# A change to a kernel

A Trainium2 kernel in Tile for eight cores. Each change is traced through the code before it is run; then its result is given, and at the end why.

## The inputs

From the reference program:

~~~python
kernel_name = 'mk_flamingo_gated_d2_seqx_r8_84c07f'
~~~

The reference program's inputs, by name, type and shape, before any split over the cores:

~~~text
x: bfloat16 [8, 256, 128]
ctx_1024: bfloat16 [8, 256, 128]
g_xattn: bfloat16 [2]
g_ffn: bfloat16 [2]
L0_xattn_WK: bfloat16 [128, 128]
L0_xattn_WQ: bfloat16 [128, 128]
L0_xattn_WV: bfloat16 [128, 128]
L0_ffn_clip_x: bfloat16 [1]
L0_ffn_clip_down: bfloat16 [1]
L0_ffn_w_gate: bfloat16 [352, 128]
L0_ffn_w_up: bfloat16 [352, 128]
L0_ffn_w_down: bfloat16 [128, 352]
L1_xattn_Wq: bfloat16 [128, 128]
L1_xattn_bq: bfloat16 [128]
L1_xattn_Wk: bfloat16 [128, 128]
L1_xattn_bk: bfloat16 [128]
L1_xattn_Wv: bfloat16 [128, 128]
L1_xattn_bv: bfloat16 [128]
L1_xattn_We: bfloat16 [128, 128]
L1_xattn_be: bfloat16 [128]
L1_ffn_gate_w: bfloat16 [128, 8]
L1_ffn_gate_b: bfloat16 [8]
L1_ffn_w1: bfloat16 [8, 128, 512]
L1_ffn_b1: bfloat16 [8, 512]
L1_ffn_w2: bfloat16 [8, 512, 128]
L1_ffn_b2: bfloat16 [8, 128]
~~~

## The kernel

This version passes the check below.

~~~python
from contextlib import ExitStack
import concourse.bass as bass
import concourse.bass_isa as bass_isa
from concourse import mybir
A = mybir.AluOpType
F = mybir.ActivationFunctionType
X = mybir.AxisListType.X
f32 = mybir.dt.float32
bf = mybir.dt.bfloat16
f16 = mybir.dt.float16
R16 = 1536.0
LIMIT = 60.0 ** 2 / 160
EXPSET = "natural_log_exp_and_others"
def input_shard_spec():
    b = (("core_a", "core_b", "hbm"), None, None)
    return {"x": b, "ctx_1024": b}
def kernel(tc, ins, outs):
    nc = tc.nc
    out = outs[0]
    P = 128
    D = 128
    V_, S_, T_, G_ = nc.vector, nc.scalar, nc.tensor, nc.gpsimd
    with tc.sbuf_pool(name="c", bufs=1) as cp, tc.psum_pool(name="ps", bufs=1) as pp, tc.manual_schedule(), ExitStack() as late:
        _n = [0]
        def sb(shape, dt=f32, name=None):
            _n[0] += 1
            return cp.tile(shape, dt, name=name or f"s{_n[0]}", tag=f"t{_n[0]}")
        def big(shape, dt=f32):
            _n[0] += 1
            return pp.tile(shape, dt, name=f"b{_n[0]}", tag="big", bufs=2)
        def small(shape, dt=f32):
            _n[0] += 1
            return sp_[0].tile(shape, dt, name=f"m{_n[0]}", tag="small", bufs=len(sp_) + 2)
        wz = sb([P, 512], bf, "wz")
        nc.vector.memset(wz[:], 0.0)
        early = ExitStack()
        sp_ = [early.enter_context(tc.psum_pool(name="ps1", bufs=1))]
        pwarm = sp_[0].tile([P, 512], f32, name="pwarm", tag="warm", bufs=1)
        def warm(*cols):
            for n in cols:
                T_.matmul(pwarm[:, 0:n], lhsT=wz[:, 0:P], rhs=wz[:, 0:n], start=True, stop=True)
        def load(eng, shape, src, dt=bf, name=None):
            t = sb(shape, dt, name)
            eng.dma_start(out=t[:], in_=src)
            return t
        def tr(dst, src, idn):
            T_.transpose(out=dst, in_=src, identity=idn)
        def mm(o, l, r, start=True, stop=True):
            T_.matmul(o, lhsT=l, rhs=r, start=start, stop=stop)
        g1 = sb([P, 8], f32, "g1")
        g2 = sb([P, 8], f32, "g2")
        ev = [sb([P, 8, D], bf, f"ev{t}") for t in range(2)]
        XY = mybir.AxisListType.XY
        sy, sc_ = nc.sync, nc.scalar
        x = load(sy, [P, 2, D], ins["x"][0].rearrange("(t p) d -> p t d", p=P), name="x")
        ctx = load(sc_, [P, 2, D], ins["ctx_1024"][0].rearrange("(t p) d -> p t d", p=P), name="ctx")
        wq = load(sy, [P, D], ins["L0_xattn_WQ"][:, :], name="wq")
        wk = load(sc_, [P, D], ins["L0_xattn_WK"][:, :], name="wk")
        S_.preload_act_table_set(EXPSET)
        cv = sb([P, 6], bf, "cv")
        wg = sb([P, 3, D], bf, "wg")
        wu = sb([P, 3, D], bf, "wu")
        wd = sb([P, 384], bf, "wd")
        V_.memset(wg[96:128, 2, :], 0.0)
        V_.memset(wu[96:128, 2, :], 0.0)
        V_.memset(wd[:, 352:384], 0.0)
        wv = load(sy, [P, D], ins["L0_xattn_WV"][:, :], name="wv")
        def small_load(j):
            k, n, o = (("g_xattn", 2, 0), ("g_ffn", 2, 2), ("L0_ffn_clip_x", 1, 4), ("L0_ffn_clip_down", 1, 5))[j]
            G_.dma_start(out=cv[:, o:o + n], in_=ins[k][:].unsqueeze(0).broadcast_to([P, n]))
        for w, k in ((wg, "L0_ffn_w_gate"), (wu, "L0_ffn_w_up")):
            sy.dma_start(out=w[:, 0:2, :], in_=ins[k][0:256].rearrange("(c p) d -> p c d", p=P))
            sy.dma_start(out=w[0:96, 2, :], in_=ins[k][256:352])
        sy.dma_start(out=wd[:, 0:352], in_=ins["L0_ffn_w_down"][:, :])
        w1 = sb([P, 8, 512], bf, "w1")
        w2 = sb([P, 8, 4, D], bf, "w2")
        def w1_load(hh):
            e = slice(hh * 4, hh * 4 + 4)
            sy.dma_start(out=w1[:, e, :], in_=ins["L1_ffn_w1"][e].rearrange("e d h -> d e h"))
        def w2_load(hh):
            e = slice(hh * 4, hh * 4 + 4)
            sy.dma_start(out=w2[:, e, :, :], in_=ins["L1_ffn_w2"][e].rearrange("e (p c) d -> p e c d", c=4))
        w1_load(0)
        b1 = load(sy, [1, 4096], ins["L1_ffn_b1"][:, :].flatten().unsqueeze(0))
        wk1 = load(sy, [P, D], ins["L1_xattn_Wk"][:, :])
        wq1 = load(sy, [P, D], ins["L1_xattn_Wq"][:, :])
        rows = sb([1, 384], bf, "rows")
        sy.dma_start(out=rows[:, 256:384], in_=ins["L1_xattn_bq"][:].unsqueeze(0))
        bqk = sb([P, 1], bf, "bqk")
        sy.dma_start(out=bqk[:, 0:1], in_=ins["L1_xattn_bq"][:].unsqueeze(1))
        w1_load(1)
        wv1 = load(sy, [P, D], ins["L1_xattn_Wv"][:, :])
        sy.dma_start(out=rows[:, 0:128], in_=ins["L1_xattn_bv"][:].unsqueeze(0))
        w2_load(0)
        w2_load(1)
        we1 = load(sy, [P, D], ins["L1_xattn_We"][:, :])
        sy.dma_start(out=rows[:, 128:256], in_=ins["L1_xattn_be"][:].unsqueeze(0))
        gw = load(sy, [P, 8], ins["L1_ffn_gate_w"][:, :])
        gbb = load(sy, [P, 8], ins["L1_ffn_gate_b"][:].unsqueeze(0).broadcast_to([P, 8]))
        b2 = load(sy, [8, D], ins["L1_ffn_b2"][:, :])
        ident = sb([P, P], bf, "ident")
        identf = sb([P, P], f32, "identf")
        for i in (ident, identf):
            G_.memset(i[:], 0.0)
            G_.affine_select(out=i[:], in_=i[:], pattern=[[-1, P]], compare_op=A.not_equal, fill=1.0, base=0, channel_multiplier=1)
        identh = sb([P, P], f16, "identh")
        V_.tensor_copy(out=identh[:], in_=ident[:])
        small_load(0)
        mask = sb([P, 256], bf, "mask")
        G_.memset(mask[:], 0.0)
        G_.affine_select(out=mask[:, 128:256], in_=mask[:, 128:256], pattern=[[-1, P]], compare_op=A.is_ge, fill=-1e30, base=0, channel_multiplier=1)
        maskT = sb([P, 256], bf, "maskT")
        G_.memset(maskT[:], 0.0)
        G_.affine_select(out=maskT[:, 128:256], in_=maskT[:, 128:256], pattern=[[1, P]], compare_op=A.is_ge, fill=-1e30, base=0, channel_multiplier=-1)
        for j in range(1, 4):
            small_load(j)
        eps = sb([P, 1], f32, "eps")
        V_.memset(eps[:], 1e-5)
        ones = sb([P, P], bf, "ones")
        V_.memset(ones[:], 1.0)
        nhalf = sb([P, 1], f32, "nhalf")
        V_.memset(nhalf[:], -0.5)
        rep = sb([P, 2, 8], f32, "rep")
        V_.memset(rep[:], 3e38)
        posw = sb([1, P], bf, "posw")
        V_.memset(posw[:], 1.0 / 128)
        ve = sb([P, 2, 16, 9], bf, "ve")
        G_.memset(ve[:], 1.0)
        V0 = sb([P, 2, 129], f32, "V0")
        V_.memset(V0[:, :, 128:129], 1.0)
        km = sb([P, 16, 256], bf, "km")
        def km_ones(r, h0):
            G_.tensor_copy(out=km[r:r + 64, h0:h0 + 8, :], in_=ident[r:r + 64, r:r + 8].unsqueeze(2).broadcast_to([64, 8, 256]))
        V_.memset(km[0:64, 0:8, :], 0.0)
        km_ones(64, 0)
        qA = [sb([P, P], bf) for t in range(2)]
        qB = [sb([P, P], bf) for t in range(2)]
        mpad = sb([P, P], bf, "mpad")
        blk = sb([P, 16], bf, "blk")
        V_.tensor_reduce(out=blk[:], in_=ident[:].rearrange("p (h e) -> p h e", h=16), axis=X, op=A.max)
        dumr = sb([P, 1], f32, "dumr")
        G_.partition_all_reduce(dumr[:], nhalf[:], 128, bass_isa.ReduceOp.max)
        cen = sb([P, P], bf, "cen")
        V_.tensor_scalar_add(out=cen[:], in0=ident[:], scalar1=-1.0 / 128)
        def ln_stats(src, mv):
            st = sb([P, 6], f32)
            V_.bn_stats(out=st[:], in_=src)
            V_.bn_aggr(out=mv, in_=st[:])
        def ln_rs(var, rs):
            l = sb([P, 2], f32)
            n = var.shape[1]
            S_.activation(l[:, 0:n], var, F.Ln, bias=eps[:, 0:1])
            S_.activation(rs, l[:, 0:n], F.Exp, scale=-0.5)
        def ln_pool(var, rs):
            l = sb([P, 1], f32)
            G_.tensor_tensor(out=l[:], in0=var, in1=eps[:, 0:1], op=A.add)
            G_.tensor_tensor(out=rs, in0=l[:], in1=nhalf[:, 0:1], op=A.pow)
        def ln_out(dst, src, mv, rs):
            V_.tensor_scalar(out=dst, in0=src, scalar1=mv[:, 0:1], scalar2=rs, op0=A.subtract, op1=A.mult)
        TS = [slice(0, P), slice(P, 256)]
        warm(512, 512, 512, 512, 512, 128)
        pT = small([P, 256], bf)
        for t in range(2):
            tr(pT[:, TS[t]], ctx[:, t, :], ident[:])
        warm(256)
        pW = small([P, P], bf)
        tr(pW[:], wk[:], ident[:])
        mv0 = sb([P, 2, 2], f32, "mv0")
        st = [sb([P, 6], f32) for t in range(2)]
        for t in range(2):
            V_.bn_stats(out=st[t][:], in_=x[:, t, :])
        for t in range(2):
            V_.bn_aggr(out=mv0[:, t, :], in_=st[t][:])
        ctxT = sb([P, 256], bf, "ctxT")
        V_.tensor_copy(out=ctxT[:], in_=pT[:])
        rs0 = sb([P, 2], f32, "rs0")
        ln_rs(mv0[:, :, 1], rs0[:])
        wkT = sb([P, P], f32, "wkT")
        V_.tensor_copy(out=wkT[:], in_=pW[:])
        pQ = small([P, 256])
        mm(pQ[:], wq[:], ctxT[:])
        pV = big([P, 2, D])
        for t in range(2):
            mm(pV[:, t, :], ctxT[:, TS[t]], wv[:])
        ST = big([P, 2, 512])
        mm(ST[:, 0, 0:128], ident[:], maskT[:, 128:256], True, False)
        mm(ST[:, 1, 0:256], ident[:], maskT[:], True, False)
        warm(256)
        xh = [sb([P, D], f32) for t in range(2)]
        for t in range(2):
            ln_out(xh[t][:], x[:, t, :], mv0[:, t, :], rs0[:, t:t + 1])
        QT = sb([P, 256], f32, "QT")
        S_.mul(out=QT[:], in_=pQ[:], mul=1.0 / 128 ** 0.5)
        pX = [small([P, P]), small([P, P])]
        pG = small([P, 256])
        tr(pX[0][:], xh[0][:], identf[:])
        mm(pG[:], wkT[:], QT[:])
        tr(pX[1][:], xh[1][:], identf[:])
        class QW:
            def __init__(self, w):
                self.w = w
                self.am, self.s, self.inv = (sb([P, 3], f32) for _ in range(3))
                self.t16 = [sb([P, D], f16) for _ in range(3)]
                self.wi = [sb([P, D], bf) for _ in range(3)]
            def absmax(self):
                V_.tensor_reduce(out=self.am[:], in_=self.w[:], axis=X, op=A.max, apply_absolute_value=True)
            def scales(self):
                V_.tensor_scalar(out=self.s[:], in0=self.am[:], scalar1=1e-30, scalar2=1.0 / 127, op0=A.max, op1=A.mult)
                V_.reciprocal(out=self.inv[:], in_=self.s[:])
            def round(self):
                for c in range(3):
                    S_.activation(self.t16[c][:], self.w[:, c, :], F.Copy, scale=self.inv[:, c:c + 1], bias=R16)
            def ints(self):
                for c in range(3):
                    V_.tensor_scalar_add(out=self.wi[c][:], in0=self.t16[c][:], scalar1=-R16)
            def turn(self):
                self.pw = small([P, 384], bf)
                for c in range(3):
                    tr(self.pw[:, c * P:(c + 1) * P], self.wi[c][:], ident[:])
        qg, qu = QW(wg), QW(wu)
        qg.absmax()
        xhT = sb([P, 256], f32, "xhT")
        for t in range(2):
            V_.tensor_copy(out=xhT[:, TS[t]], in_=pX[t][:])
        GT = sb([P, 256], f32, "GT")
        S_.copy(out=GT[:], in_=pG[:])
        S = [small([P, 256]) for t in range(2)]
        mm(S[0][:, 0:128], ident[:], mask[:, 128:256], True, False)
        mm(S[1][:], ident[:], mask[:], True, False)
        warm(128)
        mm(S[0][:, 0:128], GT[:, TS[0]], xhT[:, TS[0]], False, True)
        mm(S[1][:], GT[:, TS[1]], xhT[:], False, True)
        mm(ST[:, 0, 0:128], xhT[:, TS[0]], GT[:, TS[0]], False, False)
        mm(ST[:, 1, 0:128], xhT[:, TS[0]], GT[:, TS[1]], False, False)
        mm(ST[:, 1, 128:256], xhT[:, TS[1]], GT[:, TS[1]], False, False)
        ex = sb([P, 6], f32, "ex")
        cr = sb([P, 6], f32, "cr")
        th = sb([P, 4], f32, "th")
        S_.activation(ex[:, 0:4], cv[:, 0:4], F.Exp, scale=2.0)
        V_.tensor_scalar_add(out=cr[:, 0:4], in0=ex[:, 0:4], scalar1=1.0)
        V_.reciprocal(out=cr[:, 0:4], in_=cr[:, 0:4])
        V_.tensor_scalar(out=th[:], in0=cr[:, 0:4], scalar1=-2.0, scalar2=1.0, op0=A.mult, op1=A.add)
        S_.activation(V0[:, :, 0:128], pV[:], F.Copy, scale=th[:, 0:1])
        mx = [sb([P, 1], f32) for t in range(2)]
        PT = [sb([P, (t + 1) * P], f32) for t in range(2)]
        dg = [sb([P, P], bf) for t in range(2)]
        for t in range(2):
            V_.reduce_max(out=mx[t][:], in_=S[t][:, 0:(t + 1) * P], axis=X)
        for t in range(2):
            V_.tensor_scalar(out=dg[t][:], in0=ident[:], scalar1=mx[t][:], scalar2=-1.0, op0=A.mult, op1=A.mult)
        warm(128)
        for t in range(2):
            w = t + 1
            mm(ST[:, t, 0:w * P], ones[:], dg[t][:].unsqueeze(1).broadcast_to([P, w, P]), False, True)
        for t in range(2):
            S_.activation(PT[t][:], ST[:, t, 0:(t + 1) * P], F.Exp)
        w1p = sb([P, 8, 4, P], bf, "w1p")
        def w1mm(e):
            pb = big([P, 2, 512])
            for i in range(2):
                mm(pb[:, i, :], cen[:], w1[:, e + i, :], True, False)
            for i in range(2):
                mm(pb[:, i, :], posw[:], b1[:, (e + i) * 512:(e + i + 1) * 512], False, True)
            return pb
        def w1copy(e, pb):
            S_.copy(out=w1p[:, e:e + 2, :, :], in_=pb[:].rearrange("q e (p c) -> q e c p", c=4))
        pb0 = w1mm(0)
        w1copy(0, pb0)
        qg.scales()
        qu.absmax()
        S_.activation(ex[:, 4:6], cv[:, 4:6], F.Exp, scale=-1.0)
        bqs = sb([1, P], bf, "bqs")
        V_.tensor_scalar_mul(out=bqs[:], in0=rows[:, 256:384], scalar1=1.0 / 32 ** 0.5)
        O = [small([P, 129]) for t in range(2)]
        mm(O[0][:], PT[0][:], V0[:, 0, :])
        mm(O[1][:], PT[1][:, 0:128], V0[:, 0, :], True, False)
        mm(O[1][:], PT[1][:, 128:256], V0[:, 1, :], False, True)
        pb2_ = w1mm(2)
        qg.round()
        qu.scales()
        qu.round()
        dam, dsc, dinv = (sb([P, 1], f32) for _ in range(3))
        V_.tensor_reduce(out=dam[:], in_=wd[:], axis=X, op=A.max, apply_absolute_value=True)
        rr = [sb([P, 1], f32) for t in range(2)]
        x1 = [sb([P, D], f32) for t in range(2)]
        for t in range(2):
            V_.reciprocal(out=rr[t][:], in_=O[t][:, 128:129])
            V_.scalar_tensor_tensor(out=x1[t][:], in0=O[t][:, 0:128], scalar=rr[t][:], in1=x[:, t, :], op0=A.mult, op1=A.add)
        pk = small([P, 256])
        mm(pk[:], wk1[:], ctxT[:])
        pgm = small([P, P])
        mm(pgm[:], wq1[:], wq1[:], True, False)
        mm(pgm[:], bqs[:], bqs[:], False, True)
        pb4 = w1mm(4)
        bqf = sb([P, 1], f32, "bqf")
        kb = sb([P, 256], bf, "kb")
        x1c = sb([P, 2, D], f32, "x1c")
        x1h = [sb([P, D], f32) for t in range(2)]
        mv1 = sb([P, 2, 2], f32, "mv1")
        rs1 = sb([P, 2], f32, "rs1")
        ax = sb([P, 2], f32, "ax")
        ay = sb([P, 2], f32, "ay")
        az = sb([P, 1], f32, "az")
        st = [sb([P, 6], f32) for t in range(2)]
        wgT = sb([P, 384], bf, "wgT")
        wuT = sb([P, 384], bf, "wuT")
        sg = sb([P, 2], f32, "sg")
        thh = sb([P, 1], f32, "thh")
        for t in range(2):
            V_.bn_stats(out=st[t][:], in_=x1[t][:])
        for t in range(2):
            V_.bn_aggr(out=mv1[:, t, :], in_=st[t][:])
        ln_rs(mv1[:, :, 1], rs1[:])
        w1copy(2, pb2_)
        for t in range(2):
            V_.tensor_scalar(out=x1c[:, t, :], in0=x1[t][:], scalar1=mv1[:, t, 0:1], scalar2=None, op0=A.subtract)
        V_.tensor_scalar_add(out=cr[:, 4:6], in0=ex[:, 4:6], scalar1=1.0)
        V_.tensor_reduce(out=ax[:], in_=x1c[:], axis=X, op=A.max, apply_absolute_value=True)
        V_.reciprocal(out=cr[:, 4:6], in_=cr[:, 4:6])
        V_.tensor_mul(out=ay[:], in0=ax[:], in1=rs1[:])
        V_.tensor_scalar_mul(out=sg[:], in0=cr[:, 4:6], scalar1=1.0 / 127)
        V_.tensor_scalar_mul(out=thh[:], in0=th[:, 3:4], scalar1=0.5)
        V_.tensor_scalar(out=az[:], in0=ay[:, 0:1], scalar1=ay[:, 1:2], scalar2=sg[:, 0:1], op0=A.max, op1=A.mult)
        with tc.collective(replica_groups=[list(range(8))], shared_outs=[g1[:], g2[:], ev[0][:], ev[1][:]], sems=4) as cc:
            s_1, s_2, s_3, s_4 = cc.sems
            def gsend(m, dst, sem):
                ma = sb([P, 1], f32)
                G_.partition_all_reduce(ma[:], m, 128, bass_isa.ReduceOp.max)
                cc.remote_dma_broadcast_einops(dst[:], ma[:], remote_sem=sem, repeat="R p c -> S p (R c)")
            def grecv(dst, sem):
                cc.wait_inc(sem, 16, acquire=[dst[:]])
                g = sb([P, 1], f32)
                gi = sb([P, 1], f32)
                V_.reduce_max(out=g[:], in_=dst[:], axis=X)
                V_.reciprocal(out=gi[:], in_=g[:])
                return g, gi
            gsend(az[:], g1, s_1)
            S_.activation(kb[:], pk[:], F.Copy, scale=1.0 / 8 ** 0.5)
            gs, gm, gks, prod = sb([P, P]), sb([P, P], bf), sb([P, 256]), sb([P, 256], bf)
            S_.copy(out=gs[:], in_=pgm[:])
            G_.tensor_tensor(out=gm[:].rearrange("p (h e) -> p h e", h=16), in0=gs[:].rearrange("p (h e) -> p h e", h=16), in1=blk[:].unsqueeze(2).broadcast_to([P, 16, 8]), op=A.mult)
            G_.memset(km[64:128, 8:16, :], 0.0)
            km_ones(0, 8)
            G_.memset(mpad[:], 0.0)
            for t in range(2):
                G_.memset(qA[t][64:128, :], 0.0)
                G_.memset(qB[t][0:64, :], 0.0)
            for hd in range(16):
                r = slice(8 * hd, 8 * hd + 8)
                sy.dma_start(out=km[r, hd, :], in_=kb[r, :])
            for t in range(2):
                V_.tensor_scalar_mul(out=x1h[t][:], in0=x1c[:, t, :], scalar1=rs1[:, t:t + 1])
            pX = small([P, 256])
            for t in range(2):
                tr(pX[:, TS[t]], x1h[t][:], identf[:])
            qg.ints()
            qu.ints()
            qg.turn()
            qu.turn()
            pgk = small([P, 256])
            mm(pgk[:], gm[:], kb[:])
            pb6 = w1mm(6)
            warm(512)
            t16 = sb([P, 384], f16)
            wdq = sb([P, 384], bf)
            V_.tensor_scalar(out=dsc[:], in0=dam[:], scalar1=1e-30, scalar2=1.0 / 127, op0=A.max, op1=A.mult)
            x1T = sb([P, 256], f32, "x1T")
            S_.copy(out=x1T[:], in_=pX[:])
            S_.copy(out=wgT[:], in_=qg.pw[:])
            V_.reciprocal(out=dinv[:], in_=dsc[:])
            V_.tensor_copy(out=wuT[:], in_=qu.pw[:])
            S_.activation(t16[:], wd[:], F.Copy, scale=dinv[:, 0:1], bias=R16)
            S_.copy(out=gks[:], in_=pgk[:])
            G_.tensor_tensor(out=prod[:], in0=gks[:], in1=kb[:], op=A.mult)
            S_.preload_act_table(F.Silu)
            gx, gxi = grecv(g1, s_1)
            xq = sb([P, 256], f16, "xq")
            xqc = sb([P, 256], f16, "xqc")
            xqb = sb([P, 256], bf, "xqb")
            V_.tensor_scalar(out=xq[:], in0=x1T[:], scalar1=gxi[:], scalar2=R16, op0=A.mult, op1=A.add)
            sxg = sb([P, 3], f32, "sxg")
            V_.tensor_scalar_mul(out=sxg[:], in0=qg.s[:], scalar1=gx[:])
            V_.tensor_scalar(out=xqc[:], in0=xq[:], scalar1=R16 + 127, scalar2=R16 - 128, op0=A.min, op1=A.max)
            V_.tensor_scalar_add(out=xqb[:], in0=xqc[:], scalar1=-R16)
            pgu = [small([P, 2, 256]) for c in range(3)]
            for c in range(3):
                cs = slice(c * P, (c + 1) * P)
                mm(pgu[c][:, 0, :], wgT[:, cs], xqb[:])
                mm(pgu[c][:, 1, :], wuT[:, cs], xqb[:])
            sil = [sb([P, 256], f32) for c in range(3)]
            h = [sb([P, 256], f32) for c in range(3)]
            ah = [sb([P, 1], f32) for c in range(5)]
            def hmul(c):
                S_.activation(sil[c][:], pgu[c][:, 0, :], F.Silu, scale=sxg[:, c:c + 1])
                V_.scalar_tensor_tensor(out=h[c][:], in0=pgu[c][:, 1, :], scalar=qu.s[:, c:c + 1], in1=sil[c][:], op0=A.mult, op1=A.mult)
            def hmax(c):
                V_.tensor_reduce(out=ah[c][:], in_=h[c][:], axis=X, op=A.max, apply_absolute_value=True)
            hmul(0)
            hmul(1)
            hmax(0)
            hmul(2)
            hmax(1)
            hmax(2)
            V_.tensor_max(out=ah[3][:], in0=ah[0][:], in1=ah[1][:])
            V_.tensor_scalar(out=ah[4][:], in0=ah[2][:], scalar1=ah[3][:], scalar2=sg[:, 1:2], op0=A.max, op1=A.mult)
            w1copy(4, pb4)
            S_.copy(out=bqf[:, 0:1], in_=bqk[:, 0:1])
            w1copy(6, pb6)
            S_.preload_act_table_set(EXPSET)
            pv = small([P, 2, D])
            for t in range(2):
                mm(pv[:, t, :], ctxT[:, TS[t]], wv1[:], True, False)
                mm(pv[:, t, :], ones[0:1, :], rows[:, 0:128], False, True)
            gsend(ah[4][:], g2, s_2)
            V_.tensor_scalar(out=wdq[:], in0=t16[:], scalar1=-R16, scalar2=dsc[:, 0:1], op0=A.add, op1=A.mult)
            pw = small([P, 384], bf)
            for c in range(3):
                tr(pw[:, c * P:(c + 1) * P], wdq[:, c * P:(c + 1) * P], ident[:])
            pf = small([16, 256])
            mm(pf[:], blk[:], prod[:])
            warm(512, 512, 512)
            wdT = sb([P, 3, D], bf, "wdT")
            S_.copy(out=ve[:, :, :, 0:8], in_=pv[:].rearrange("p t (h e) -> p t h e", h=16))
            V_.tensor_copy(out=wdT[:], in_=pw[:].rearrange("p (c d) -> p c d", c=3))
            gh, ghi = grecv(g2, s_2)
            hq = [sb([P, 256], f16) for c in range(3)]
            hqc = [sb([P, 256], f16) for c in range(3)]
            hqb = [sb([P, 256], bf) for c in range(3)]
            pd = [small([P, D]) for t in range(2)]
            S_.activation(hq[1][:], h[1][:], F.Copy, scale=ghi[:], bias=R16)
            S_.activation(hq[2][:], h[2][:], F.Copy, scale=ghi[:], bias=R16)
            V_.tensor_scalar(out=hq[0][:], in0=h[0][:], scalar1=ghi[:], scalar2=R16, op0=A.mult, op1=A.add)
            so = sb([P, 1], f32, "so")
            def clip(c):
                V_.tensor_scalar(out=hqc[c][:], in0=hq[c][:], scalar1=R16 + 127, scalar2=R16 - 128, op0=A.min, op1=A.max)
            def unbias(c):
                V_.tensor_scalar_add(out=hqb[c][:], in0=hqc[c][:], scalar1=-R16)
            clip(0)
            V_.tensor_scalar(out=so[:], in0=gh[:], scalar1=gx[:], scalar2=th[:, 2:3], op0=A.mult, op1=A.mult)
            unbias(0)
            clip(1)
            clip(2)
            unbias(1)
            unbias(2)
            for c in range(3):
                for t in range(2):
                    mm(pd[t][:], hqb[c][:, TS[t]], wdT[:, c, :], c == 0, c == 2)
                if c < 2:
                    warm(256)
            warm(512, 512)
            fm, f1, safe = sb([16, 1]), sb([1, 1]), sb([1, 1], mybir.dt.int32)
            V_.reduce_max(out=fm[:], in_=pf[:], axis=X)
            x2 = [sb([P, D], f32) for t in range(2)]
            x2h = [sb([P, D], bf) for t in range(2)]
            mv2 = [sb([P, 2], f32) for t in range(2)]
            rs2 = [sb([P, 1], f32) for t in range(2)]
            st = [sb([P, 6], f32) for t in range(2)]
            x2T = [sb([P, P], bf) for t in range(2)]
            for t in range(2):
                V_.scalar_tensor_tensor(out=x2[t][:], in0=pd[t][:], scalar=so[:], in1=x1[t][:], op0=A.mult, op1=A.add)
            for t in range(2):
                V_.bn_stats(out=st[t][:], in_=x2[t][:])
            pf1 = small([1, 16])
            mm(pf1[:], fm[:], identf[0:16, 0:16])
            warm(512, 512, 512)
            for t in range(2):
                V_.bn_aggr(out=mv2[t][:], in_=st[t][:])
                ln_rs(mv2[t][:, 1:2], rs2[t][:])
            V_.reduce_max(out=f1[:], in_=pf1[:], axis=X)
            V_.tensor_scalar(out=safe[:], in0=f1[:], scalar1=LIMIT, scalar2=None, op0=A.is_le)
            ok = nc.values_load(safe[:], engines=(mybir.EngineType.PE, mybir.EngineType.DVE), min_val=0, max_val=1, skip_runtime_bounds_check_because="a comparison gives 0 or 1")
            for t in range(2):
                ln_out(x2h[t][:], x2[t][:], mv2[t][:], rs2[t][:])
            def make_q(t):
                pX = small([P, P], bf)
                tr(pX[:], x2h[t][:], ident[:])
                warm(256)
                V_.tensor_copy(out=x2T[t][:], in_=pX[:])
                pq = small([P, P])
                mm(pq[:], wq1[:], x2T[t][:])
                warm(256)
                V_.tensor_scalar_add(out=qA[t][0:64, :], in0=pq[0:64, :], scalar1=bqf[0:64, 0:1])
                V_.tensor_scalar_add(out=qB[t][64:128, :], in0=pq[64:128, :], scalar1=bqf[64:128, 0:1])
            mxs = sb([P, 16], f32, "mxs")
            def shift(t):
                with tc.If(ok < 1, preferred_fallthrough_block=False):
                    for hp in range(8):
                        ps = small([P, 2, 256])
                        for i in range(2):
                            mm(ps[:, i, :], (qA if hp < 4 else qB)[t][:], km[:, hp * 2 + i, :])
                        V_.reduce_max(out=mxs[:, hp * 2:hp * 2 + 2], in_=ps[:], axis=X)
                    V_.tensor_scalar_mul(out=mpad[:, 64:72], in0=mxs[:, 0:8], scalar1=-1.0)
                    V_.tensor_scalar_mul(out=mpad[:, 0:8], in0=mxs[:, 8:16], scalar1=-1.0)
                    pX = small([P, P], bf)
                    tr(pX[:], mpad[:], ident[:])
                    V_.tensor_copy(out=qA[t][64:72, :], in_=pX[64:72, :])
                    V_.tensor_copy(out=qB[t][0:8, :], in_=pX[0:8, :])
            make_q(0)
            shift(0)
            at = sb([P, 2, D], bf, "at")
            ri = sb([P, 2, 16], f32, "ri")
            def two(shape, dt=f32):
                return [sb(shape, dt) for t in range(2)]
            atT, x3, x3h, x3T1 = two([P, P], bf), two([P, D]), two([P, D], f16), two([P, P], f16)
            mv3, rs3, m8, sgm, msk, nmid, Wt = two([P, 2]), two([P, 1]), two([P, 8]), two([P, 8]), two([P, 8]), two([P, 1]), two([P, 8])
            lg = two([P, 8])
            acc2 = two([P, D])
            WtT, acc, ob = two([8, P], bf), two([P, D]), two([P, D], bf)
            gwp = sb([P, 8], f32, "gwp")
            gwh = sb([P, 2, 8], bf, "gwh")
            def gwprep():
                pb = small([P, 8])
                mm(pb[:], cen[:], gw[:])
                V_.scalar_tensor_tensor(out=gwp[:], in0=gbb[:], scalar=1.0 / 128, in1=pb[:], op0=A.mult, op1=A.add)
                V_.tensor_copy(out=gwh[:, 0, :], in_=gwp[:])
                V_.tensor_sub(out=gwh[:, 1, :], in0=gwp[:], in1=gwh[:, 0, :])
            units = [(t, jp, ip) for t in range(2) for jp in range(2) for ip in range(2)]
            scs, ees, po = {}, {}, {}
            def scores(u):
                t, jp, ip = u
                ts = slice(t * P, (t + 1) * P)
                sc = scs[u] = big([P, 2, 2, 2, P])
                for ii in range(2):
                    for jj in range(2):
                        hd = (ip * 2 + ii) * 4 + jp * 2 + jj
                        for kt in range(2):
                            mm(sc[:, ii, jj, kt, :], km[:, hd, kt * P:(kt + 1) * P], (qA if hd < 8 else qB)[t][:])
                _n[0] += 1
                ee = ees[u] = cp.tile([P, 2, 2, 2, P], bf, name=f"ee{_n[0]}", tag="ee", bufs=3)
                S_.activation(ee[:], sc[:], F.Exp)
            def pv_(u):
                t, jp, ip = u
                if jp == 0 and ip == 0:
                    po[t] = small([P, 16, 9])
                for ii in range(2):
                    for jj in range(2):
                        hd = (ip * 2 + ii) * 4 + jp * 2 + jj
                        for kt in range(2):
                            mm(po[t][:, hd, :], ees[u][:, ii, jj, kt, :], ve[:, kt, hd, :], kt == 0, kt == 1)
            def attn_norm(t):
                if t == 0:
                    V_.reciprocal(out=ri[:, t, :], in_=po[t][:, :, 8])
                V_.tensor_mul(out=at[:, t, :].rearrange("p (h e) -> p h e", h=16), in0=po[t][:, :, 0:8], in1=ri[:, t, :].unsqueeze(2).broadcast_to([P, 16, 8]))
            def attn_turn(t):
                pX = small([P, P], bf)
                tr(pX[:], at[:, t, :], ident[:])
                V_.tensor_copy(out=atT[t][:], in_=pX[:])
            def attn_out(t):
                pe_ = small([P, D])
                mm(pe_[:], ones[0:1, :], rows[:, 128:256], True, False)
                mm(pe_[:], atT[t][:], we1[:], False, True)
                V_.scalar_tensor_tensor(out=x3[t][:], in0=pe_[:], scalar=th[:, 1:2], in1=x2[t][:], op0=A.mult, op1=A.add)
                ln_stats(x3[t][:], mv3[t][:])
                ln_pool(mv3[t][:, 1:2], rs3[t][:])
            def x3_norm(t):
                ln_out(x3h[t][:], x3[t][:], mv3[t][:], rs3[t][:])
            def x3_turn(t):
                pX = small([P, P], f16)
                tr(pX[:], x3h[t][:], identh[:])
                V_.tensor_scalar_add(out=x3T1[t][:], in0=pX[:], scalar1=1.0)
            def gates(t):
                pgt = small([P, 8])
                mm(pgt[:], x3T1[t][:], gwh[:, 0, :], True, False)
                mm(pgt[:], x3T1[t][:], gwh[:, 1, :], False, True)
                V_.tensor_copy(out=lg[t][:], in_=pgt[:])
                yield
                V_.max(out=m8[t][:], in_=lg[t][:])
                V_.tensor_scalar(out=nmid[t][:], in0=m8[t][:, 0:1], scalar1=m8[t][:, 1:2], scalar2=-0.5, op0=A.add, op1=A.mult)
                S_.activation(sgm[t][:], lg[t][:], F.Tanh, bias=nmid[t][:])
                V_.tensor_copy(out=rep[:, t, 0:2], in_=m8[t][:, 0:2])
                V_.match_replace(out=msk[t][:], in_to_replace=rep[:, t, :], in_values=lg[t][:], imm_value=-3e38)
                V_.tensor_scalar(out=msk[t][:], in0=msk[t][:], scalar1=-3e38, scalar2=thh[:, 0:1], op0=A.is_equal, op1=A.mult)
                yield
            def weights(t):
                V_.scalar_tensor_tensor(out=Wt[t][:], in0=sgm[t][:], scalar=1.0, in1=msk[t][:], op0=A.add, op1=A.mult)
            def weights_turn(t):
                pwt = small([8, P])
                tr(pwt[:], Wt[t][:], identf[:])
                V_.tensor_copy(out=WtT[t][:], in_=pwt[:])
            def b2add(t):
                pb2 = small([P, D])
                mm(pb2[:], WtT[t][:], b2[:])
                V_.tensor_add(out=acc2[t][:], in0=pb2[:], in1=acc2[t][:])
            hgs = {}
            def up(t, ep):
                ph = big([P, 2, 4, P])
                for ee in range(2):
                    for c in range(4):
                        mm(ph[:, ee, c, :], w1p[:, ep * 2 + ee, c, :], x3T1[t][:])
                _n[0] += 1
                hg = hgs[t, ep] = cp.tile([P, 2, 4, P], bf, name=f"hg{_n[0]}", tag="hg", bufs=3)
                S_.activation(hg[:], ph[:], F.Gelu)
            def down(t, ep):
                for ee in range(2):
                    py = small([P, D])
                    e = ep * 2 + ee
                    for c in range(4):
                        mm(py[:], hgs[t, ep][:, ee, c, :], w2[:, e, c, :], c == 0, c == 3)
                    if e == 1:
                        V_.tensor_scalar_mul(out=acc2[t][:], in0=py[:], scalar1=Wt[t][:, 1:2])
                        continue
                    a = acc2 if e in (3, 5) else acc
                    V_.scalar_tensor_tensor(out=(ob if e == 7 else a)[t][:], in0=py[:], scalar=Wt[t][:, e:e + 1], in1=(x3 if e == 0 else a)[t][:], op0=A.mult, op1=A.add)
                if ep == 2:
                    V_.tensor_add(out=acc[t][:], in0=acc[t][:], in1=acc2[t][:])
            scores(units[0])
            scores(units[1])
            make_q(1)
            shift(1)
            gwprep()
            for n in range(2, 6):
                scores(units[n])
                pv_(units[n - 2])
            scores(units[6])
            attn_norm(0)
            attn_turn(0)
            pv_(units[4])
            attn_out(0)
            scores(units[7])
            S_.preload_act_table(F.Gelu)
            pv_(units[5])
            warm(512)
            pv_(units[6])
            warm(512)
            pv_(units[7])
            V_.reciprocal(out=ri[:, 1, :], in_=po[1][:, :, 8])
            attn_norm(1)
            attn_turn(1)
            x3_norm(0)
            x3_turn(0)
            gt0, gt1 = gates(0), gates(1)
            next(gt0)
            up(0, 0)
            next(gt0)
            attn_out(1)
            up(0, 1)
            weights(0)
            early.close()
            sp_[:] = [late.enter_context(tc.psum_pool(name="ps2", bufs=1)), None]
            up(0, 2)
            down(0, 0)
            x3_norm(1)
            x3_turn(1)
            up(0, 3)
            next(gt1)
            down(0, 1)
            weights_turn(0)
            b2add(0)
            up(1, 0)
            next(gt1)
            weights(1)
            down(0, 2)
            up(1, 1)
            down(0, 3)
            cc.remote_dma_broadcast_einops(ev[0][:], ob[0][:], remote_sem=s_3, repeat="R p f -> S p R f")
            up(1, 2)
            down(1, 0)
            up(1, 3)
            down(1, 1)
            weights_turn(1)
            b2add(1)
            down(1, 2)
            down(1, 3)
            cc.remote_dma_broadcast_einops(ev[1][:], ob[1][:], remote_sem=s_4, repeat="R p f -> S p R f")
            cc.wait_inc(s_3, 16, acquire=[ev[0][:]])
            nc.sync.dma_start(out=out[:, 0:128, :].rearrange("r p d -> p r d"), in_=ev[0][:])
            cc.wait_inc(s_4, 16, acquire=[ev[1][:]])
        nc.sync.dma_start(out=out[:, 128:256, :].rearrange("r p d -> p r d"), in_=ev[1][:])
~~~

## The check

Each version is built for the chip and then run in the instruction-level simulator with its race detector on. The run must end, and the outputs must be finite and agree with the reference within bounds. A version can fail by a data race, a semaphore race, a deadlock, NaN or inf, wrong values, a read of memory that it has not written, or a refusal by the build. The simulator fills memory that was never written with NaN and refuses most reads of bytes that still belong to an earlier tile. Tile gives a tile its slot at its first write; tiles of one tag take their slots in the order in which the code first writes them, while other ready work may be reordered; a deadlock over slots is found when the kernel is built.

## Change 1, to the kernel above

~~~diff
--- before.py
+++ after.py
@@ -135,7 +135,7 @@
         km_ones(64, 0)
         qA = [sb([P, P], bf) for t in range(2)]
         qB = [sb([P, P], bf) for t in range(2)]
-        mpad = sb([P, P], bf, "mpad")
+        mpad = sb([P, P], f32, "mpad")
         blk = sb([P, 16], bf, "blk")
         V_.tensor_reduce(out=blk[:], in_=ident[:].rearrange("p (h e) -> p h e", h=16), axis=X, op=A.max)
         dumr = sb([P, 1], f32, "dumr")
@@ -254,6 +254,16 @@
             mm(ST[:, t, 0:w * P], ones[:], dg[t][:].unsqueeze(1).broadcast_to([P, w, P]), False, True)
         for t in range(2):
             S_.activation(PT[t][:], ST[:, t, 0:(t + 1) * P], F.Exp)
+        warm(512)
+        qg.scales()
+        qu.absmax()
+        S_.activation(ex[:, 4:6], cv[:, 4:6], F.Exp, scale=-1.0)
+        bqs = sb([1, P], bf, "bqs")
+        V_.tensor_scalar_mul(out=bqs[:], in0=rows[:, 256:384], scalar1=1.0 / 32 ** 0.5)
+        O = [small([P, 129]) for t in range(2)]
+        mm(O[0][:], PT[0][:], V0[:, 0, :])
+        mm(O[1][:], PT[1][:, 0:128], V0[:, 0, :], True, False)
+        mm(O[1][:], PT[1][:, 128:256], V0[:, 1, :], False, True)
         w1p = sb([P, 8, 4, P], bf, "w1p")
         def w1mm(e):
             pb = big([P, 2, 512])
@@ -264,21 +274,10 @@
             return pb
         def w1copy(e, pb):
             S_.copy(out=w1p[:, e:e + 2, :, :], in_=pb[:].rearrange("q e (p c) -> q e c p", c=4))
-        pb0 = w1mm(0)
-        w1copy(0, pb0)
-        qg.scales()
-        qu.absmax()
-        S_.activation(ex[:, 4:6], cv[:, 4:6], F.Exp, scale=-1.0)
-        bqs = sb([1, P], bf, "bqs")
-        V_.tensor_scalar_mul(out=bqs[:], in0=rows[:, 256:384], scalar1=1.0 / 32 ** 0.5)
-        O = [small([P, 129]) for t in range(2)]
-        mm(O[0][:], PT[0][:], V0[:, 0, :])
-        mm(O[1][:], PT[1][:, 0:128], V0[:, 0, :], True, False)
-        mm(O[1][:], PT[1][:, 128:256], V0[:, 1, :], False, True)
-        pb2_ = w1mm(2)
         qg.round()
         qu.scales()
         qu.round()
+        pb = w1mm(0)
         dam, dsc, dinv = (sb([P, 1], f32) for _ in range(3))
         V_.tensor_reduce(out=dam[:], in_=wd[:], axis=X, op=A.max, apply_absolute_value=True)
         rr = [sb([P, 1], f32) for t in range(2)]
@@ -291,7 +290,6 @@
         pgm = small([P, P])
         mm(pgm[:], wq1[:], wq1[:], True, False)
         mm(pgm[:], bqs[:], bqs[:], False, True)
-        pb4 = w1mm(4)
         bqf = sb([P, 1], f32, "bqf")
         kb = sb([P, 256], bf, "kb")
         x1c = sb([P, 2, D], f32, "x1c")
@@ -311,7 +309,9 @@
         for t in range(2):
             V_.bn_aggr(out=mv1[:, t, :], in_=st[t][:])
         ln_rs(mv1[:, :, 1], rs1[:])
-        w1copy(2, pb2_)
+        w1copy(0, pb)
+        pb = w1mm(2)
+        warm(512)
         for t in range(2):
             V_.tensor_scalar(out=x1c[:, t, :], in0=x1[t][:], scalar1=mv1[:, t, 0:1], scalar2=None, op0=A.subtract)
         V_.tensor_scalar_add(out=cr[:, 4:6], in0=ex[:, 4:6], scalar1=1.0)
@@ -335,19 +335,17 @@
                 V_.reciprocal(out=gi[:], in_=g[:])
                 return g, gi
             gsend(az[:], g1, s_1)
-            S_.activation(kb[:], pk[:], F.Copy, scale=1.0 / 8 ** 0.5)
-            gs, gm, gks, prod = sb([P, P]), sb([P, P], bf), sb([P, 256]), sb([P, 256], bf)
-            S_.copy(out=gs[:], in_=pgm[:])
-            G_.tensor_tensor(out=gm[:].rearrange("p (h e) -> p h e", h=16), in0=gs[:].rearrange("p (h e) -> p h e", h=16), in1=blk[:].unsqueeze(2).broadcast_to([P, 16, 8]), op=A.mult)
             G_.memset(km[64:128, 8:16, :], 0.0)
             km_ones(0, 8)
             G_.memset(mpad[:], 0.0)
             for t in range(2):
                 G_.memset(qA[t][64:128, :], 0.0)
                 G_.memset(qB[t][0:64, :], 0.0)
+            S_.activation(kb[:], pk[:], F.Copy, scale=1.0 / 8 ** 0.5)
             for hd in range(16):
                 r = slice(8 * hd, 8 * hd + 8)
                 sy.dma_start(out=km[r, hd, :], in_=kb[r, :])
+            w1copy(2, pb)
             for t in range(2):
                 V_.tensor_scalar_mul(out=x1h[t][:], in0=x1c[:, t, :], scalar1=rs1[:, t:t + 1])
             pX = small([P, 256])
@@ -355,12 +353,14 @@
                 tr(pX[:, TS[t]], x1h[t][:], identf[:])
             qg.ints()
             qu.ints()
+            gm, prod = sb([P, P], bf), sb([P, 256], bf)
+            V_.tensor_mul(out=gm[:].rearrange("p (h e) -> p h e", h=16), in0=pgm[:].rearrange("p (h e) -> p h e", h=16), in1=blk[:].unsqueeze(2).broadcast_to([P, 16, 8]))
             qg.turn()
             qu.turn()
+            pb4 = w1mm(4)
             pgk = small([P, 256])
             mm(pgk[:], gm[:], kb[:])
-            pb6 = w1mm(6)
-            warm(512)
+            warm(512, 512)
             t16 = sb([P, 384], f16)
             wdq = sb([P, 384], bf)
             V_.tensor_scalar(out=dsc[:], in0=dam[:], scalar1=1e-30, scalar2=1.0 / 127, op0=A.max, op1=A.mult)
@@ -370,8 +370,6 @@
             V_.reciprocal(out=dinv[:], in_=dsc[:])
             V_.tensor_copy(out=wuT[:], in_=qu.pw[:])
             S_.activation(t16[:], wd[:], F.Copy, scale=dinv[:, 0:1], bias=R16)
-            S_.copy(out=gks[:], in_=pgk[:])
-            G_.tensor_tensor(out=prod[:], in0=gks[:], in1=kb[:], op=A.mult)
             S_.preload_act_table(F.Silu)
             gx, gxi = grecv(g1, s_1)
             xq = sb([P, 256], f16, "xq")
@@ -382,6 +380,7 @@
             V_.tensor_scalar_mul(out=sxg[:], in0=qg.s[:], scalar1=gx[:])
             V_.tensor_scalar(out=xqc[:], in0=xq[:], scalar1=R16 + 127, scalar2=R16 - 128, op0=A.min, op1=A.max)
             V_.tensor_scalar_add(out=xqb[:], in0=xqc[:], scalar1=-R16)
+            V_.tensor_mul(out=prod[:], in0=pgk[:], in1=kb[:])
             pgu = [small([P, 2, 256]) for c in range(3)]
             for c in range(3):
                 cs = slice(c * P, (c + 1) * P)
@@ -405,12 +404,12 @@
             V_.tensor_scalar(out=ah[4][:], in0=ah[2][:], scalar1=ah[3][:], scalar2=sg[:, 1:2], op0=A.max, op1=A.mult)
             w1copy(4, pb4)
             S_.copy(out=bqf[:, 0:1], in_=bqk[:, 0:1])
-            w1copy(6, pb6)
             S_.preload_act_table_set(EXPSET)
             pv = small([P, 2, D])
             for t in range(2):
                 mm(pv[:, t, :], ctxT[:, TS[t]], wv1[:], True, False)
                 mm(pv[:, t, :], ones[0:1, :], rows[:, 0:128], False, True)
+            pb6 = w1mm(6)
             gsend(ah[4][:], g2, s_2)
             V_.tensor_scalar(out=wdq[:], in0=t16[:], scalar1=-R16, scalar2=dsc[:, 0:1], op0=A.add, op1=A.mult)
             pw = small([P, 384], bf)
@@ -429,6 +428,7 @@
             pd = [small([P, D]) for t in range(2)]
             S_.activation(hq[1][:], h[1][:], F.Copy, scale=ghi[:], bias=R16)
             S_.activation(hq[2][:], h[2][:], F.Copy, scale=ghi[:], bias=R16)
+            w1copy(6, pb6)
             V_.tensor_scalar(out=hq[0][:], in0=h[0][:], scalar1=ghi[:], scalar2=R16, op0=A.mult, op1=A.add)
             so = sb([P, 1], f32, "so")
             def clip(c):
@@ -485,16 +485,14 @@
             def shift(t):
                 with tc.If(ok < 1, preferred_fallthrough_block=False):
                     for hp in range(8):
-                        ps = small([P, 2, 256])
                         for i in range(2):
-                            mm(ps[:, i, :], (qA if hp < 4 else qB)[t][:], km[:, hp * 2 + i, :])
-                        V_.reduce_max(out=mxs[:, hp * 2:hp * 2 + 2], in_=ps[:], axis=X)
+                            mm(pwarm[:, i * 256:i * 256 + 256], (qA if hp < 4 else qB)[t][:], km[:, hp * 2 + i, :])
+                        V_.reduce_max(out=mxs[:, hp * 2:hp * 2 + 2], in_=pwarm[:].rearrange("p (i k) -> p i k", i=2), axis=X)
                     V_.tensor_scalar_mul(out=mpad[:, 64:72], in0=mxs[:, 0:8], scalar1=-1.0)
                     V_.tensor_scalar_mul(out=mpad[:, 0:8], in0=mxs[:, 8:16], scalar1=-1.0)
-                    pX = small([P, P], bf)
-                    tr(pX[:], mpad[:], ident[:])
-                    V_.tensor_copy(out=qA[t][64:72, :], in_=pX[64:72, :])
-                    V_.tensor_copy(out=qB[t][0:8, :], in_=pX[0:8, :])
+                    tr(pwarm[:, 0:P], mpad[:], identf[:])
+                    V_.tensor_copy(out=qA[t][64:72, :], in_=pwarm[64:72, 0:P])
+                    V_.tensor_copy(out=qB[t][0:8, :], in_=pwarm[0:8, 0:P])
             make_q(0)
             shift(0)
             at = sb([P, 2, D], bf, "at")
@@ -605,12 +603,17 @@
                     V_.tensor_add(out=acc[t][:], in0=acc[t][:], in1=acc2[t][:])
             scores(units[0])
             scores(units[1])
+            scores(units[2])
+            pv_(units[0])
             make_q(1)
+            scores(units[3])
+            pv_(units[1])
             shift(1)
             gwprep()
-            for n in range(2, 6):
-                scores(units[n])
-                pv_(units[n - 2])
+            scores(units[4])
+            pv_(units[2])
+            scores(units[5])
+            pv_(units[3])
             scores(units[6])
             attn_norm(0)
             attn_turn(0)
@@ -623,17 +626,18 @@
             pv_(units[6])
             warm(512)
             pv_(units[7])
-            V_.reciprocal(out=ri[:, 1, :], in_=po[1][:, :, 8])
-            attn_norm(1)
-            attn_turn(1)
+            warm(512)
             x3_norm(0)
             x3_turn(0)
+            V_.reciprocal(out=ri[:, 1, :], in_=po[1][:, :, 8])
             gt0, gt1 = gates(0), gates(1)
             next(gt0)
             up(0, 0)
+            attn_norm(1)
+            attn_turn(1)
             next(gt0)
+            up(0, 1)
             attn_out(1)
-            up(0, 1)
             weights(0)
             early.close()
             sp_[:] = [late.enter_context(tc.psum_pool(name="ps2", bufs=1)), None]
~~~

### Trace

1. Hunks in order.
- `mpad` goes from bf to f32, so 512 bytes per partition instead of 256.
- The scales, `bqs` and `O` block moves ahead of the `w1mm` definition, and `warm(512)` is added (tag "warm", one bank).
- `w1mm(0)` moves after `qu.round()`. Copy 0 and `w1mm(2)` move after `ln_rs`, under the name `pb` (tag "big", 2 slots of 2 banks).
- `gs` and `gks` vanish. `gm` and `prod` become VectorE multiplies straight from `pgm` and `pgk` (tag "small", 3 slots).
- The `kb` activation moves below the Pool memsets, and copy 2 goes after the km DMAs.
- `pb4` is made before `pgk`. `pb6` is made after `pv` and copied after the `hq` activations.
- `shift` uses `pwarm` in place of small tiles.
- The scores/pv order changes, as does the order of `attn_norm(1)`, `attn_turn(1)` and `up(0,1)`.

2. PSUM total: big takes 2×2 banks, small takes 3 and warm takes 1, which makes 8. No PSUM tile changes its size. SBUF gains 256 bytes for `mpad` and loses 512 (`gs`) and 1024 (`gks`).

3. Can "big" run out of slots? The first writes come in the order pV, ST, w1mm(0), w1mm(2), w1mm(4), w1mm(6), scores.
- w1mm(0) takes pV's slot, whose last reader is `S_.activation(V0...)`, above it.
- w1mm(2) takes ST's slot, last read by the `F.Exp` lines into `PT`, above it.
- w1mm(4) needs w1mm(0) to be copied, and `w1copy(0, pb)` stands before `pb = w1mm(2)`.
- w1mm(6) needs w1mm(2) to be copied: `w1copy(2, pb)` stands after the km DMAs, well above.
- scores(0) and scores(1) need `w1copy(4, pb4)` and `w1copy(6, pb6)`, both earlier.

Each release lies above its need, so no cycle forms here.

4. Does the reused name `pb` copy a wrong tile? `w1copy(0, pb)` runs in Python before `pb = w1mm(2)`, and `w1copy(2, pb)` runs before any other assignment at that level. `gwprep` and `w1mm` have local `pb`. All four slices 0:2, 2:4, 4:6 and 6:8 of `w1p` are written before `up`.

5. "small" with three slots around the first exchange. O[0] and O[1] are freed by the `x1` lines. Then pk, pgm and pX are first written.
- At `qg.turn()`, pgm and pX are held, and pk is freed by the `kb` activation above.
- At `qu.turn()`, the holders are pX, qg.pw and pgm. pgm is freed by `V_.tensor_mul(out=gm...)`, one line above the turns.
- `pgk` then finds pX, qg.pw and qu.pw. pX is freed by `S_.copy(out=x1T[:]...)`, which stands below.

Is that last one a deadlock? The copy is on ScalarE, behind kb, copy 2 and earlier work. It needs only the finished `tr(pX...)`, so nothing ahead of it waits on pgk, and TensorE gets its slot.

6. `prod` now reads `pgk` after the `grecv` and the `xqb` line, so pgk's slot is held longer. The three `pgu` tiles need three slots: qg.pw (freed by `wgT`), qu.pw (freed by `wuT`) and pgk (freed by `prod`, above `pgu`). VectorE reaches `prod` after `grecv(g1, s_1)`, which waits on a send issued earlier by Pool from `az`. None of that needs pgu. Next come pv, pw and pf into slots freed by `hmul`; pd takes those of pv and pw, while pf stays until `fm`. It fits in three.

7. Operand legality of the two multiplies. `gm`: in0 is pgm, fp32 in PSUM; in1 is blk in SBUF, broadcast along the free dim; the output is bf16 in SBUF. `prod`: pgk in PSUM and kb in SBUF. The Trainium skill's PSUM page allows a VectorE instruction one tensor input from PSUM, and each has exactly one. The arithmetic is the former product without the fp32 intermediate copy, so the values stay. `blk` is written by `V_.tensor_reduce` far above, and `kb` by ScalarE before its readers.

8. `km` and kb: the Pool lines `G_.memset(km[64:128, 8:16, :], 0.0)` and `km_ones(0, 8)` still stand before the sixteen DMAs, and the kb activation stands before them too. Row r=0..7 of head 0 and r=120..127 of head 15 land over the fills as in the old order.

9. `shift` on `pwarm`, [P,512] fp32, one bank. Trip hp=0: i=0 writes columns 0:256, i=1 writes 256:512, and the reduce views all 512 as (i=2,k=256) into `mxs[:, 0:2]`. hp=4 uses qB and heads 8 and 9; hp=7 writes `mxs[:, 14:16]`. Does the second start=True harm the first half? It clears written-bits, not data, per the Trainium skill's PSUM page, and no later matmul accumulates there. Reuse between trips is one tile written by TensorE and read by VectorE, an order that Tile supplies.

10. The transpose: `tr(pwarm[:, 0:P], mpad[:], identf[:])` is fp32 in, fp32 identity and fp32 out, so the dtypes agree, as they must when a transpose writes the input dtype. With `mpad` left bf16 this would clash, but hunk 1 changed it. `G_.memset(mpad[:], 0.0)` fills all 128 columns. The copies read partitions 64:72 and 0:8 into the same partitions of qA and qB, and the bf16 rounding now happens there.

11. Does `pwarm` outlive its pool? The last `warm(512)` follows `pv_(units[7])`, and `early.close()` comes after `weights(0)`. shift(0) and shift(1) both precede it.

12. Attention order: scores 0,1,2, pv0, make_q(1), scores 3, pv1, shift(1), gwprep, scores 4, pv2, scores 5, pv3, scores 6. Units 0–3 are t=0; unit 4 first reads qA[1] and comes after shift(1). Tag "ee" has 3 slots: scores 3 needs pv0 and has it; scores 4 needs pv1; scores 5 pv2; scores 6 pv3; scores 7 pv4. Each precedes. In "small", po[0] is now held across make_q(1): po[0], pX and pq make three. gwprep's tile comes after `x2T` frees pX, and shift takes no small slot.

13. Tail: po[1] is held until `attn_norm(1)`, now after `up(0, 0)`. Meanwhile x3_turn's pX and gates' pgt make three in all. `ri[:, 1, :]` is written before `attn_norm(1)` reads it, and `attn_turn(1)` before `attn_out(1)`. `up(0,0)` and `up(0,1)` fill two hg slots of three, and up(0,2) the third, before `down(0,0)`. The Gelu table preload still follows scores(7), the last Exp.

14. Weighing: no step left a fault. The riskiest new access is pgk held across the first receive with three pgu tiles behind it; it closes with `V_.tensor_mul(out=prod[:], in0=pgk[:], in1=kb[:])` standing before them. Next is the fp32 transpose into pwarm, closed by the new `mpad` dtype and `identf`. The forecast is a pass.

Verdict before the run: it passes the check (chance of passing: 89 in 100).

### Result

The version passed the check.

## Why change 1 passed

A near version deadlocked:

~~~text
concourse.bass_interp.DeadlockException: Deadlock detected!
Tile m257_785 (needed by I-784, BassTileConditionalBlock from kernel.py::486) is waiting for a slot of tag 'small' of pool 'ps1' (bufs=3); only 1 of that tag's slots is held (by m252_747), but this control-flow block can't start until as many are free as its body uses.
If the tiles on a line above must be live at the same time, raise bufs= for their tag or give some of them another tag.
Core 0, ins I-824, InstMatmult from kernel.py::49 deadlocked waiting for instruction I-784, BassTileConditionalBlock from kernel.py::486 to start in instruction I-824
[cut]
~~~

From that version to this one:

~~~diff
--- before.py
+++ after.py
@@ -136,5 +136,5 @@
         qA = [sb([P, P], bf) for t in range(2)]
         qB = [sb([P, P], bf) for t in range(2)]
-        mpad = sb([P, P], bf, "mpad")
+        mpad = sb([P, P], f32, "mpad")
         blk = sb([P, 16], bf, "blk")
         V_.tensor_reduce(out=blk[:], in_=ident[:].rearrange("p (h e) -> p h e", h=16), axis=X, op=A.max)
@@ -486,14 +486,12 @@
                 with tc.If(ok < 1, preferred_fallthrough_block=False):
                     for hp in range(8):
-                        ps = small([P, 2, 256])
                         for i in range(2):
-                            mm(ps[:, i, :], (qA if hp < 4 else qB)[t][:], km[:, hp * 2 + i, :])
-                        V_.reduce_max(out=mxs[:, hp * 2:hp * 2 + 2], in_=ps[:], axis=X)
+                            mm(pwarm[:, i * 256:i * 256 + 256], (qA if hp < 4 else qB)[t][:], km[:, hp * 2 + i, :])
+                        V_.reduce_max(out=mxs[:, hp * 2:hp * 2 + 2], in_=pwarm[:].rearrange("p (i k) -> p i k", i=2), axis=X)
                     V_.tensor_scalar_mul(out=mpad[:, 64:72], in0=mxs[:, 0:8], scalar1=-1.0)
                     V_.tensor_scalar_mul(out=mpad[:, 0:8], in0=mxs[:, 8:16], scalar1=-1.0)
-                    pX = small([P, P], bf)
-                    tr(pX[:], mpad[:], ident[:])
-                    V_.tensor_copy(out=qA[t][64:72, :], in_=pX[64:72, :])
-                    V_.tensor_copy(out=qB[t][0:8, :], in_=pX[0:8, :])
+                    tr(pwarm[:, 0:P], mpad[:], identf[:])
+                    V_.tensor_copy(out=qA[t][64:72, :], in_=pwarm[64:72, 0:P])
+                    V_.tensor_copy(out=qB[t][0:8, :], in_=pwarm[0:8, 0:P])
             make_q(0)
             shift(0)
~~~

The place most easily broken is `shift(1)` in its new position. `pv_(units[0])` and `pv_(units[1])` now stand above it, and `po[0]` is a "small" tile held until `attn_norm(0)`, which stands below. In the earlier order `shift(1)` came before any `pv_`, so `po[0]` did not yet hold a slot there.

The near version kept `ps = small([P, 2, 256])` and `pX = small([P, P], bf)` inside the `tc.If`: nine tiles over eight trips plus one, on three slots. The rule comes from the message: a control-flow block cannot start until as many slots are free as its body uses. It reports bufs=3 and one slot held by `m252_747`. That is `po[0]`: after it the name counter gives 253 and 254 to the two tiles of `make_q(1)` and 255 and 256 to the two of `scores(units[3])`, so the first `ps` of `shift(1)` is m257, the tile that waits. Two slots are free, the body uses three, and the release stands behind the block, so neither moves. The build therefore gives no program.

This version removes the demand. `mm(pwarm[:, i * 256:i * 256 + 256], ...)` and `tr(pwarm[:, 0:P], mpad[:], identf[:])` use a tile that is already live, so the body takes no "small" slot. The f32 `mpad` goes with it: the PSUM page says a transpose writes its input dtype uncast, and `pwarm` is f32. A bf16 `mpad` there was not run.

The trace in hindsight. The forecast was right. Step 12 decided it: "po[0] is now held across make_q(1)" and "shift takes no small slot", with step 11 showing that `pwarm` is still live. The recount agrees: 4 + 3 + 1 = 8 banks, and three "ee" slots each freed by the `pv_` above.

The weighing is weaker. Step 14 ranks `pgk` as the riskiest access, while the near version failed at the conditional block. No step states that such a block needs all its slots free at its start, so step 12 closed the real risk without naming it. The pass settles the `pgk` hold for the checker. It settles the f32 transpose only as far as the build accepts it, since that line stands in the `tc.If` arm and nothing printed shows that the run entered the arm. It settles nothing about the chip.

To carry over. When work is moved across a `tc.If`, count for each tag the pool slots held at its start by tiles released only after it, and check that the slots its body takes for tiles not already live are free besides those.
